# A change to a kernel

A Trainium2 kernel in raw Bass. Each change is traced through the code before it is run; then its result is given, and at the end why.

## The inputs

From the reference program:

~~~python
kernel_name = 'mk_metaformer_d4_conv_nchw512_r4_8f98a1'
~~~

The reference program's inputs, by name, type and shape:

~~~text
x: float32 [2, 128, 48, 48]
L0_conv_gn_w: float32 [128]
L0_conv_gn_b: float32 [128]
L0_conv_qkv_w: float32 [384, 128, 3, 3]
L0_conv_qkv_b: float32 [384]
L0_conv_scale: float32 [8]
L0_conv_out_w: float32 [128, 128, 3, 3]
L0_conv_out_b: float32 [128]
L0_ffn_gate_w: float32 [128, 8]
L0_ffn_w1: float32 [8, 128, 512]
L0_ffn_b1: float32 [8, 512]
L0_ffn_w2: float32 [8, 512, 128]
L0_ffn_b2: float32 [8, 128]
L0_ffn_ln_g: float32 [128]
L0_ffn_ln_b: float32 [128]
L1_conv_Wq: float32 [16, 128]
L1_conv_bq: float32 [16]
L1_conv_Wk: float32 [16, 128]
L1_conv_bk: float32 [16]
L1_conv_Wv: float32 [128, 128]
L1_conv_bv: float32 [128]
L1_ffn_Wr: float32 [128, 8]
L1_ffn_br: float32 [8]
L1_ffn_W1: float32 [8, 128, 512]
L1_ffn_b1: float32 [8, 512]
L1_ffn_W2: float32 [8, 512, 128]
L1_ffn_b2: float32 [8, 128]
L2_conv_conv_w: float32 [32, 128, 1, 1]
L2_conv_conv_b: float32 [32]
L2_conv_conv_k_w: float32 [1, 2, 1, 1]
L2_conv_conv_k_b: float32 [1]
L2_conv_conv_k2_w: float32 [1, 2, 1, 1]
L2_conv_conv_k2_b: float32 [1]
L2_conv_conv_kernel_w: float32 [25, 1, 1, 1]
L2_conv_conv_kernel_b: float32 [25]
L2_conv_conv_kernel2_w: float32 [9, 1, 1, 1]
L2_conv_conv_kernel2_b: float32 [9]
L2_conv_adap_bias: float32 [32]
L2_conv_atrous_bias: float32 [32]
L2_conv_fuse_w: float32 [128, 64, 1, 1]
L2_conv_fuse_b: float32 [128]
L2_ffn_weight: float32 [128, 128]
L2_ffn_bias: float32 [128]
L3_conv_dw_w: float32 [128, 1, 3, 3]
L3_conv_dw_b: float32 [128]
L3_conv_bn1_g: float32 [128]
L3_conv_bn1_b: float32 [128]
L3_conv_bn1_m: float32 [128]
L3_conv_bn1_v: float32 [128]
L3_conv_pw_w: float32 [128, 128, 1, 1]
L3_conv_pw_b: float32 [128]
L3_conv_bn2_g: float32 [128]
L3_conv_bn2_b: float32 [128]
L3_conv_bn2_m: float32 [128]
L3_conv_bn2_v: float32 [128]
L3_ffn_router_w: float32 [128, 8]
L3_ffn_w1: float32 [8, 128, 256]
L3_ffn_w2: float32 [8, 256, 128]
L3_ffn_w3: float32 [8, 128, 256]
~~~

## The kernel

This version passes the check below. Parts that the changes do not touch are left out, as marked.

~~~python
import concourse.bass as bass
from concourse import mybir
from concourse.alu_op_type import AluOpType as ALU
from contextlib import ExitStack
F32 = mybir.dt.float32
F32R = mybir.dt.float32r
BF16 = mybir.dt.bfloat16
I32 = mybir.dt.int32
ACT = mybir.ActivationFunctionType
AX = mybir.AxisListType
ds = bass.ds
B, C, H, W = 2, 128, 48, 48
ROWS = B * H
TR = 8
T = TR * W
# ... lines 16 to 18 left out
NC = NTOK // 128
CH = T // 128
PW = W + 2
PF = W + 4
NH, DH = 8, 16
E = 8
QY, QX = 3, 8
WY, WX = QY + 6, QX + 6
KEYS = WY * WX
NQ = QY * QX
SPI = H // QY
NBLK = W // QX
HG = NH // 2
# ... lines 32 to 34 left out
GROUP = 4
PARTS = 2
JUDGED = C + E
TILES = {top: (top * (NTOK // PARTS) + E * 127) // 128 for top in (1, 2)}
SLOTS = {top: -(-TILES[top] // GROUP) * GROUP for top in (1, 2)}
# ... lines 40 to 43 left out
        self.engine, self.semaphore, self.count = engine, semaphore, 0
# ... lines 45 to 59 left out
    ("earlier", 128), ("tile_number", SLOTS[2]), ("order", E), ("lower", E * E),
# ... lines 61 to 72 left out
class Stage:
    def __init__(self, nc, name):
        self.nc, self.name, self.sems, self.ctx = nc, name, [], ExitStack()
    def sb(self, name, shape, dt=F32):
        return self.ctx.enter_context(self.nc.sbuf_tensor(f"{self.name}_{name}", shape, dt))
    def ps(self, name, shape=(128, 512), dt=F32):
        return self.ctx.enter_context(self.nc.psum_tensor(f"{self.name}_{name}", list(shape), dt))
    def sem(self, name):
# ... lines 81 to 98 left out
def layer_norm(nc, P, name, X, eps, out, loads=()):
    HELD = 4
    with Stage(nc, name) as s:
        rows = s.sb("rows", [128, NC, C])
        stats = s.sb("stats", [128, NC, 6])
        total, apart, squared, var, shifted, inv_var = (s.sb(n, [128, NC]) for n in ("total", "apart", "squared", "var", "shifted", "inv_var"))
        scale, shift = s.sb("scale", [128, NC]), s.sb("shift", [128, NC])
# ... lines 106 to 108 left out
        rows_turned, copied, measured, step, root_in, root_out, scale_ready = map(
            s.sem, ("rows_turned", "copied", "measured", "step", "root_in", "root_out", "scale_ready"))
        normed_by_dve, normed_by_act, turned_back, stored = map(s.sem, ("normed_by_dve", "normed_by_act", "turned_back", "stored"))
        by_dve, by_act = range(CH - 1), range(CH - 1, CH)
        with nc.Block() as block:
            @block.sync
            def _(sp):
                for target, source, arrived in loads:
                    sp.dma_start(target, source).then_inc(arrived, 16)
            @block.tensor
            def _(pe):
                for t in range(NT):
                    if t >= 2:
                        pe.wait_ge(copied, t - 1)
                    for j in range(CH):
                        last = pe.transpose(turned[t % 2][:, j * 128:(j + 1) * 128], chunk(X, t * CH + j), P("identity"))
                    last.then_inc(rows_turned, 1)
                for t in range(NT):
                    pe.wait_ge(normed_by_dve, t + 1)
                    pe.wait_ge(normed_by_act, t + 1)
                    if t >= HELD:
                        pe.wait_ge(stored, t - HELD + 1)
                    for j in range(CH):
                        last = pe.transpose(back[t % HELD][:, j * 128:(j + 1) * 128], normed[t % HELD][:, j, :], P("identity"))
                    last.then_inc(turned_back, 1)
            @block.scalar
            def _(act):
                act.preload_act_table(ACT.Sqrt)
                for t in range(NT):
                    act.wait_ge(rows_turned, t + 1)
                    act.activation(rows[:, t * CH:(t + 1) * CH, :].rearrange("p n c -> p (n c)"), turned[t % 2][:, 0:T], ACT.Copy).then_inc(copied, 1)
                act.wait_ge(root_in, 1)
                act.activation(scale[:, :], inv_var[:, :], ACT.Sqrt).then_inc(root_out, 1)
# ... lines 142 to 156 left out
            def _(dve):
# ... lines 158 to 174 left out
                for t in range(NT):
                    if t >= HELD:
                        dve.wait_ge(turned_back, t - HELD + 1)
                    for j in by_dve:
                        n = t * CH + j
                        last = dve.tensor_scalar(normed[t % HELD][:, j, :], rows[:, n, :], scale[:, n:n + 1], shift[:, n:n + 1], ALU.mult, ALU.add)
                    last.then_inc(normed_by_dve, 1)
def clear_padding(engine, image):
    for row, rows in ((0, 1), (PW - 1, 2), (2 * PW - 1, 1)):
        engine.memset(image[:, row:row + rows, :].bitcast(F32), 0.0)
    for b in range(B):
# ... lines 186 to 192 stand in the diff
        square = s.sb("square", [128, B])
        group = s.sb("group", [128, B, 2])
        var, shifted, inv, rstd, gain, shift, drop = (
            s.sb(n, [128, B]) for n in ("var", "shifted", "inv", "rstd", "gain", "shift", "drop"))
        grouped = s.ps("grouped")
        step, moments_ready, grouped_ready, inv_ready, rstd_ready, affine_ready, weights_split, second_ready = map(
            s.sem, ("step", "moments_ready", "grouped_ready", "inv_ready", "rstd_ready", "affine_ready", "weights_split", "second_ready"))
        side_rounded = s.sem("side_rounded")
# ... lines 201 to 206 stand in the diff
                clear_padding(pool, low)
                pool.wait_ge(tables_loaded, 32)
                for rounded in tables_rounded:
                    last = pool.memset(rounded[:, :, :].bitcast(F32), 0.0)
                last.then_inc(side_rounded, 1)
                pool.wait_ge(side_rounded, 1)
                for rounded, given in zip(tables_rounded, tables):
                    last = pool.tensor_copy(rounded[0:1 + QY + QX, :, :], given[:, :, :])
                last.then_inc(side_rounded, 1)
                pool.wait_ge(side_rounded, 2)
                pool.tensor_scalar(tables_rounded[1][0:1, :, :], P("scale", rows=1).rearrange("p (h a) -> p h a", a=1)
                                   .broadcast_to([1, NH, NQ]), -1.0, None, ALU.mult)
                pool.wait_ge(weights_split, 1)
                pool.tensor_tensor(weights_low, weights, weights_high, ALU.subtract)
            @block.vector
            def _(dve):
# ... lines 223 to 241 left out
                dve.tensor_scalar(shift[:, :], drop[:, :], -1.0, P("gn_b"), ALU.mult, ALU.add).then_inc(affine_ready, 1)
# ... lines 243 to 249 left out
            def _(pe):
                pe.wait_ge(moments_ready, 1)
                pe.matmul(grouped[:, 0:2 * B], P("group_mean"), moments[:, :, :].rearrange("p b s -> p (b s)"),
                          start=True, stop=True).then_inc(grouped_ready, 1)
            @block.scalar
            def _(act):
                act.wait_ge(weights_loaded, 32)
                act.activation(weights_high, weights, ACT.Copy).then_inc(weights_split, 1)
                act.wait_ge(inv_ready, 1)
                act.activation(rstd[:, :], inv[:, :], ACT.Sqrt).then_inc(rstd_ready, 1)
                act.wait_ge(affine_ready, 1)
                act.activation(full[:, H:2 * H, :], XN[:, H:2 * H, :], ACT.Identity, bias=shift[:, 1:2], scale=gain[:, 1:2])
                act.activation(inside(high, 1), XN[:, H:2 * H, :], ACT.Identity, bias=shift[:, 1:2], scale=gain[:, 1:2]).then_inc(second_ready, 1)
def attention_layer(nc, P, high, low, wqkv_high, wqkv_low, wout, masks, query_side, V, Q, K, X):
# ... lines 264 to 267 left out
    with Stage(nc, "l0") as s:
# ... lines 269 to 287 left out
        conv_ready, conv_used, skipped, step = map(s.sem, ("conv_ready", "conv_used", "skipped", "step"))
        squared, summed, inv_ready, factor_ready, scaled = (
            [s.sem(f"{n}{m}") for m in range(2)] for n in ("squared", "summed", "inv_ready", "factor_ready", "scaled"))
        prepared, weights_rounded, weights_split = map(s.sem, ("prepared", "weights_rounded", "weights_split"))
        zeroed = [s.sem(f"zeroed{k}") for k in range(2)]
        queries_loaded = [s.sem(f"queries_loaded{k}") for k in range(2)]
        parts_rounded, parts_split, keys_rounded, keys_split, values_staged = map(
            s.sem, ("parts_rounded", "parts_split", "keys_rounded", "keys_split", "values_staged"))
        scored, exped, v_turned, v_ready, mixed_ready, sums_inverted, own_ready, normed_ready, o_turned, o_stored, strip_rounded, strip_split = map(
            s.sem, ("scored", "exped", "v_turned", "v_ready", "mixed_ready", "sums_inverted", "own_ready", "normed_ready",
# ... lines 298 to 325 left out
        with nc.Block() as block:
            @block.sync
            def _(sp):
                for k in range(STRIPS):
                    if k < 2:
                        sp.wait_ge(zeroed[k], 1)
                    else:
                        sp.wait_ge(scored, (k - 1) * UPS)
                    sp.wait_ge(parts_split, k + 1)
                    for h in range(NH):
                        part = slice(h * DH, (h + 1) * DH)
                        sp.dma_start(queries[k % 2][part, :, h, :].bitcast(F32), parts[k % 2][part, :, :].bitcast(F32)).then_inc(queries_loaded[k % 2], 16)
# ... lines 338 to 377 left out
            def _(pe):
# ... lines 379 to 391 left out
                def score(n):
# ... lines 393 to 398 left out
                    for g in range(2):
                        at = n % UPS * 2 + g
                        target = scores[u][0:KEYS, g * NH * NQ:(g + 1) * NH * NQ]
# ... lines 402 to 430 left out
                def turn(n):
# ... lines 432 to 435 left out
                    for g in range(2):
                        target = turned_o[u][:, 0:2 * HG * NQ].rearrange("c (r g x) -> c r g x", g=2, x=QX)[:, :, g, :]
# ... lines 438 to 515 left out
            def _(dve):
# ... lines 517 to 520 left out
                def invert(m, t):
                    dve.wait_ge(summed[m], t + 1)
                    link(dve.tensor_scalar(factor[m][:, :, :], rows48(lengths[m][:, 0:T]), 1e-6, None, ALU.add))
                    dve.reciprocal(factor[m][:, :, :], factor[m][:, :, :]).then_inc(inv_ready[m], 1)
                def scale(m, t):
# ... lines 526 to 532 left out
                def normalise(n):
# ... lines 534 to 540 left out
                    dve.tensor_tensor(own[u][:, :, :], along(inv[u][:, :], HG),
                                      P("own_head", rows=HG * NQ).rearrange("q (a h) -> q a h", a=1).broadcast_to([HG * NQ, 4, HG]), ALU.mult).then_inc(own_ready, 1)
                    dve.wait_ge(own_ready, n + 1)
                    dve.tensor_tensor(normed[u][:, :, :].rearrange("q g (p h d) -> q (g p) h d", p=2, d=DH),
                                      mix[:, :, 0:VA - 1].rearrange("q r (h d) -> q r h d", d=DH),
                                      own[u][:, :, :].rearrange("q r (h a) -> q r h a", a=1).broadcast_to([HG * NQ, 4, HG, DH]), ALU.mult).then_inc(normed_ready, 1)
# ... lines 547 to 554 left out
                for t in range(NT):
# ... lines 556 to 559 left out
                    if t == NT - 3:
                        dve.memset(queries[0][:, :, :, :].bitcast(F32), 0.0).then_inc(zeroed[0], 1)
# ... lines 562 to 588 left out
def mixture(nc, P, name, X, room, eps, judge, bias, top, renormalise, w_in, w_out, b2, act_func, weights_loaded, loads, slots, slots_cleared, results,
            earlier, ones, second=None, gated_unit=False):
    G = GROUP
    NP = NC // PARTS
    TP = NP // CH
    tiles = TILES[top]
    groups = SLOTS[top] // G
    HID = 256 if gated_unit else 512
    HC = HID // 128
    OWN = w_in.shape[1] // E
    SENT = 1.3 * NP * top
    COST = 1.45 if gated_unit else 1.95
    norm_at = [26.0 * b for b in range(PARTS)]
    sent_at = [24.0 + SENT * b for b in range(PARTS)]
# ... lines 603 to 608 stand in the diff
        tokens = [room[:, :, :].rearrange("p r w -> p (r w)")[:, b * NP * C:(b + 1) * NP * C].rearrange("p (n c) -> p n c", c=C) for b in both]
        others = [s.sb(f"others{b}", [128, NP, C]) for b in both] if top == 2 else None
        stats = [s.sb(f"stats{b}", [128, NP, 6]) for b in both]
        total, apart, squared, var, shifted, inv_var = (
            [s.sb(f"{n}{b}", [128, NP]) for b in both] for n in ("total", "apart", "squared", "var", "shifted", "inv_var"))
        outputs = 2 if second else 1
        rstd, scale, shift = ([[s.sb(f"{n}{m}{b}", [128, NP]) for m in range(outputs)] for b in both] for n in ("rstd", "scale", "shift"))
        logits, below_peak, left, near, place = (
            [s.sb(f"{n}{b}", [128, NP, E]) for b in both] for n in ("logits", "below_peak", "left", "near", "place"))
        pick = [[s.sb(f"pick{k}{b}", [128, NP, E]) for k in range(top)] for b in both]
        peak = [[s.sb(f"peak{k}{b}", [128, NP]) for k in range(top)] for b in both]
        best, behind, summed = ([s.sb(f"{n}{b}", [128, NP]) for b in both] for n in ("best", "behind", "summed"))
# ... lines 621 to 630 left out
        XIN, RING, HELD = 3, 4, 3
# ... lines 632 to 639 left out
        rows_turned, rows_copied, x_turned_ready, xg_ready, own_ready, pre_ready, gate_ready, h_ready, out_ready, y_ready, back_turned, added = map(
            s.sem, ("rows_turned", "rows_copied", "x_turned_ready", "xg_ready", "own_ready", "pre_ready", "gate_ready", "h_ready",
                    "out_ready", "y_ready", "back_turned", "added"))
        measured, root_in, root_out, scale_ready, tokens_ready, kept_ready, picked, ranked, slots_ready, codes_ready, exp_in, exp_out, landed, mixing, step = (
            [s.sem(f"{n}{b}") for b in both] for n in (
                "measured", "root_in", "root_out", "scale_ready", "tokens_ready", "kept_ready", "picked", "ranked", "slots_ready",
                "codes_ready", "exp_in", "exp_out", "landed", "mixing", "step"))
        folded, biased, w_scaled, table_loaded = map(s.sem, ("folded", "biased", "w_scaled", "table_loaded"))
        x_loaded = [s.sem(f"x_loaded{u}") for u in range(XIN)]
        stored = [s.sem(f"stored{u}") for u in range(2)]
        fetched = [[s.sem(f"fetched{b}{i}") for i in range(TP)] for b in both]
# ... lines 651 to 671 left out
        with nc.Block() as block:
            @block.tensor
            def _(pe):
                def part(b):
                    for t in range(TP):
                        yield norm_at[b] + t
                        n = b * TP + t
                        if b > 0 and t == 0:
                            pe.wait_ge(slots_ready[b - 1], top)
# ... lines 681 to 686 left out
                    pe.wait_ge(rows_copied, (b + 1) * TP)
# ... lines 688 to 694 left out
                    for r in range(-2, tiles + 2):
# ... lines 696 to 704 left out
                        if 0 <= r < tiles:
# ... lines 706 to 712 left out
                            last.then_inc(pre_ready, 1)
                        if 0 <= r - 2 < tiles:
# ... lines 715 to 718 left out
                            if n >= 4:
                                pe.wait_ge(y_ready, n - 4 + 1)
                            e = expert(r - 2)
                            for c in range(HC):
                                last = pe.matmul(out[n % 2][:, 0:C], h[(n - 2) % HELD][:, c * 128:(c + 1) * 128],
# ... lines 724 to 730 stand in the diff
                        if n >= 2:
                            pe.wait_ge(added, n - 1)
                        if top == 2:
                            pe.wait_ge(mixing[b], 2 * i + 2)
                        else:
                            pe.wait_ge(fetched[b][i], 16 * CH)
                        for j in range(CH):
                            last = pe.transpose(turned[n % 2][:, j * C:(j + 1) * C], tokens[b][:, i * CH + j, :], P("identity"))
                        last.then_inc(back_turned, 1)
                def fold():
                    yield expert_at[0] - 12
                    pe.wait_ge(*weights_loaded)
# ... lines 743 to 749 left out
            def _(act):
                def part(b):
                    if b == 0:
                        act.preload_act_table(ACT.Sqrt)
                    for t in range(TP):
                        yield norm_at[b] + t + 0.5
                        n = b * TP + t
                        act.wait_ge(rows_turned, n + 1)
                        act.activation(rows[b][:, t * CH:(t + 1) * CH, :].rearrange("p n c -> p (n c)"), turned[n % 2][:, 0:CH * JUDGED], ACT.Copy).then_inc(rows_copied, 1)
                    yield norm_at[b] + 8
                    for m in range(outputs):
                        act.wait_ge(root_in[b], m + 1)
                        act.activation(rstd[b][m][:, :], inv_var[b][:, :] if m == 0 else shifted[b][:, :], ACT.Sqrt).then_inc(root_out[b], 1)
                    for j in range(NP):
# ... lines 764 to 777 stand in the diff
                        if not renormalise:
                            act.activation(below_peak[b][:, :, :], below_peak[b][:, :, :], ACT.Exp).then_inc(exp_out[b], 1)
                        act.activation(behind[b][:, :], behind[b][:, :], ACT.Exp).then_inc(exp_out[b], 1)
                    if b == 0:
                        yield expert_at[0] - 5
                        act.preload_act_table(act_func)
                    for r in range(-2, tiles + 3):
                        yield expert_at[b] + r * COST + 0.1
                        n = b * tiles + r
                        if 0 <= r + 2 < tiles:
                            act.wait_ge(x_turned_ready, n + 2 + 1)
                            if n + 2 >= RING:
                                act.wait_ge(pre_ready, n + 2 - RING + 1)
                            act.activation(xg[(n + 2) % RING][:, :], x_turned[n % 2][:, 0:128], ACT.Copy).then_inc(xg_ready, 1)
                        if 0 <= r < tiles:
                            act.wait_ge(pre_ready, n + 1)
# ... lines 794 to 797 left out
                            else:
                                if n >= HELD:
                                    act.wait_ge(out_ready, n - HELD + 1)
                                for c in range(HC):
                                    last = act.activation(h[n % HELD][:, c * 128:(c + 1) * 128], pre[n % 2][:, c * 128:(c + 1) * 128], act_func,
                                                          bias=own[n % RING][:, HID + c:HID + c + 1])
# ... lines 804 to 810 left out
                def fold():
                    yield expert_at[0] - 9
                    act.wait_ge(folded, 1)
                    for e in range(E):
                        act.activation(w_in[:, e * OWN:e * OWN + HID], w_in[:, e * OWN:e * OWN + HID], ACT.Copy, scale=P("ln_g")).then_inc(w_scaled, 1)
                weave(*[part(b) for b in both], *([fold()] if second else []))
            @block.vector
            def _(dve):
                def part(b):
                    link = Chain(dve, step[b])
                    dve.memset(counted[b][:, NP, :], 0.0)
                    for t in range(TP):
                        yield norm_at[b] + t + 1
                        dve.wait_ge(rows_copied, b * TP + t + 1)
# ... lines 825 to 842 left out
                    dve.wait_ge(root_out[b], outputs)
# ... lines 844 to 856 left out
                    source = logits[b]
                    for k in range(top):
# ... lines 859 to 863 left out
                        if k + 1 < top:
                            link(dve.scalar_tensor_tensor(left[b][:, :, :], pick[b][k][:, :, :], MISSING, source[:, :, :], ALU.mult, ALU.add))
                            source = left[b]
                    if top == 1:
                        dve.tensor_copy(counted[b][:, 0:NP, :], pick[b][0][:, :, :]).then_inc(picked[b], 1)
                    else:
                        dve.tensor_tensor(counted[b][:, 0:NP, :], pick[b][0][:, :, :], pick[b][1][:, :, :], ALU.add).then_inc(picked[b], 1)
# ... lines 871 to 909 left out
                    for r in range(-2, tiles + 2):
                        yield expert_at[b] + r * COST + 0.2
                        n = b * tiles + r
                        if r == -2:
                            dve.wait_ge(codes_ready[b], 1)
                            if b == 0:
                                dve.wait_ge(*weights_loaded)
# ... lines 917 to 920 left out
                        if 0 <= r + 2 < tiles:
                            if n + 2 >= RING:
                                dve.wait_ge(pre_ready, n + 2 - RING + 1)
# ... lines 924 to 926 left out
                        if gated_unit:
                            if 0 <= r < tiles:
                                dve.wait_ge(gate_ready, n + 1)
                                if n >= HELD:
                                    dve.wait_ge(out_ready, n - HELD + 1)
                                dve.tensor_tensor(h[n % HELD][:, :], gated[n % HELD][:, :], pre[n % 2][:, HID:2 * HID], ALU.mult).then_inc(h_ready, 1)
                        elif 0 <= r - 2 < tiles:
                            u, a = b * groups + (r - 2) // G, (r - 2) % G
                            dve.wait_ge(out_ready, n - 2 + 1)
                            if u >= 2:
# ... lines 937 to 948 stand in the diff
                                else:
                                    last = dve.tensor_scalar(tokens[b][:, n, :], tokens[b][:, n, :], weight[b][0][:, n:n + 1], None, ALU.mult)
                            last.then_inc(mixing[b], 1)
                            dve.wait_ge(mixing[b], 2 * i + 1)
                            for n in chunks:
                                last = dve.scalar_tensor_tensor(tokens[b][:, n, :], others[b][:, n, :], weight[b][1][:, n:n + 1], tokens[b][:, n, :], ALU.mult, ALU.add)
                            last.then_inc(mixing[b], 1)
                        if i >= 1:
                            n = b * TP + i - 1
                            dve.wait_ge(back_turned, n + 1)
                            dve.tensor_tensor(tile(X, n), tile(X, n), rows48(turned[n % 2][:, 0:T]), ALU.add).then_inc(added, 1)
                def fold():
                    yield expert_at[0] - 5
# ... lines 962 to 965 left out
            @block.gpsimd
            def _(pool):
                def part(b):
                    yield sent_at[b]
                    if b == 0:
# ... lines 971 to 978 stand in the diff
                    last = (b + 1) * groups
                    pool.wait_ge(landed[b], 16 * NP * top)
                    for u in range(2):
# ... lines 982 to 987 stand in the diff
            @block.sync
# ... lines 989 to 995 stand in the diff
                        if g >= XIN:
                            sp.wait_ge(x_turned_ready, until(g - XIN))
                        sp.dma_start(x_in[g % XIN][:, :, :], of_group(slots[b], i)).then_inc(x_loaded[g % XIN], 16)
                def store(b):
                    for i in range(groups):
                        yield expert_at[b] + (i + 1) * G * COST + 5
                        g = b * groups + i
                        sp.wait_ge(y_ready, until(g))
                        sp.dma_start(of_group(results[b], i), y[g % 2][:, :, :]).then_inc(stored[g % 2], 16)
                for target, source, arrived in loads:
                    sp.dma_start(target, source).then_inc(arrived, 16)
                weave(*[program(b) for b in both for program in (fetch, store)])
def attention(nc, P, XN, X):
    KEYS = H * W
# ... lines 1010 to 1018 left out
    RING = 6
    with Stage(nc, "at") as s:
        q, k = (s.sb(n, [STK, NTOK], F32R) for n in ("q", "k"))
        high = [s.sb(f"high{m}", [128, T], F32R) for m in range(2)]
        v = s.sb("v", [128, NC, VC])
        with ExitStack() as first:
            proj = [first.enter_context(nc.psum_tensor(f"at_proj{m}", [128, 512], F32)) for m in range(2)]
            values = [first.enter_context(nc.psum_tensor(f"at_values{u}", [128, 512], F32)) for u in range(2)]
            projected, copied, proj_used, valued, values_used = map(s.sem, ("projected", "copied", "proj_used", "valued", "values_used"))
            with nc.Block() as block:
                @block.tensor
                def _(pe):
                    for t in range(NT):
                        for m, weights in enumerate(("wq", "wk")):
                            if t:
                                pe.wait_ge(proj_used, 2 * t - 1 + m)
                            pe.matmul(rows48(proj[m][0:128, 0:T]), P(weights), XN[:, t * TR:(t + 1) * TR, :], start=True, stop=True).then_inc(projected, 1)
                        if t >= 2:
                            pe.wait_ge(values_used, t - 1)
                        for j in range(CH):
                            last = pe.matmul(values[t % 2][:, j * C:(j + 1) * C], chunk(XN, t * CH + j), P("wv"), start=True, stop=True)
                        last.then_inc(valued, 1)
                @block.scalar
                def _(act):
                    for t in range(NT):
                        for m, (out, bias) in enumerate(((q, "bq"), (k, "bk"))):
                            act.wait_ge(projected, 2 * t + m + 1)
                            if t:
                                act.wait_ge(proj_used, 2 * t - 1 + m)
                            act.activation(high[m][0:STK, :], proj[m][0:STK, 0:T], ACT.Identity, bias=P(bias, rows=STK))
                            act.activation(out[:, t * T:(t + 1) * T], proj[m][0:STK, 0:T], ACT.Identity, bias=P(bias, rows=STK)).then_inc(copied, 1)
                @block.vector
                def _(dve):
                    dve.memset(v[:, :, C:VC], 1.0)
                    for t in range(NT):
                        for m, (out, bias, low) in enumerate(((q, "bq", LOW_Q), (k, "bk", LOW_K))):
                            rows = slice(low, low + DH)
                            dve.wait_ge(copied, 2 * t + m + 1)
                            dve.scalar_tensor_tensor(out[rows, t * T:(t + 1) * T], proj[m][rows, 0:T], P(bias)[rows, :], high[m][rows, :],
                                                     ALU.add, ALU.subtract).then_inc(proj_used, 1)
                        dve.wait_ge(valued, t + 1)
                        dve.tensor_copy(v[:, t * CH:(t + 1) * CH, 0:C], values[t % 2][:, 0:T].rearrange("p (n c) -> p n c", c=C)).then_inc(values_used, 1)
# ... lines 1061 to 1072 left out
        q_staged, sampled_ready, sampled_used, peaks_ready, peaks_turned, peaks_staged, scored, exped, mixed_ready, normed_ready, mix_turned, added, step = map(
            s.sem, ("q_staged", "sampled_ready", "sampled_used", "peaks_ready", "peaks_turned", "peaks_staged", "scored", "exped",
                    "mixed_ready", "normed_ready", "mix_turned", "added", "step"))
        peak_step, inv_ready = s.sem("peak_step"), s.sem("inv_ready")
# ... lines 1077 to 1083 left out
        with nc.Block() as block:
            @block.gpsimd
            def _(pool):
                pool.tensor_copy(staged[0][:, :], q[:, 0:T]).then_inc(q_staged, 1)
                def stage(g, u, b, after):
                    if after is not None:
                        pool.wait_ge(scored, g * KC + SCORES)
                        pool.tensor_copy(staged[1 - u][:, :], q[:, ds((g + 1) * T, T)]).then_inc(q_staged, 1)
                groups(pool, stage)
# ... lines 1093 to 1146 left out
            def _(act):
                act.preload_act_table(ACT.Exp)
                act.sem_inc(exped, SCORES)
                def body(g, u, b, after):
                    for n in range(KC):
                        act.wait_ge(scored, g * KC + n + 1 + SCORES)
                        act.wait_ge(mixed_ready, g * KC + n + 1)
                        act.activation(probs[n % RING][:, :], scores[n % SCORES][:, 0:T], ACT.Exp).then_inc(exped, 1)
                groups(act, body)
            @block.vector
            def _(dve):
# ... lines 1158 to 1187 left out
                def body(g, u, b, after):
                    before = not (isinstance(g, int) and g == 0)
# ... lines 1190 to 1210 left out
def dynamic_conv(nc, P, XN, X):
    TAPS = 10
    CM = 32
    with Stage(nc, "dc") as s:
# ... lines 1215 to 1219 left out
        bias = s.sb("bias", [128, 1])
# ... lines 1221 to 1228 left out
        zeroed, step, mean_ready, g_pre, g_ready, bias_pre, pre_ready, act_taken, dve_taken, filters_ready, conv_ready, conv_used = map(
            s.sem, ("zeroed", "step", "mean_ready", "g_pre", "g_ready", "bias_pre", "pre_ready", "act_taken", "dve_taken",
                    "filters_ready", "conv_ready", "conv_used"))
# ... lines 1232 to 1236 left out
        with nc.Block() as block:
            @block.gpsimd
            def _(pool):
                pool.memset(F[:, :, :], 0.0).then_inc(zeroed, 1)
                for b in range(B):
                    pool.wait_ge(f_rounded, b + 1)
                    image = slice(b * PF, (b + 1) * PF)
                    pool.tensor_tensor(f_low[:, image, :], F[:, image, :], f_high[:, image, :], ALU.subtract).then_inc(f_split, 1)
# ... lines 1245 to 1270 left out
            def _(act):
                act.preload_act_table(ACT.Relu)
                act.wait_ge(zeroed, 1)
                for t in range(NT):
                    act.wait_ge(pre_ready, t + 1)
                    for j in range(2):
                        target, first = copy_of_f(t, j)
                        last = act.activation(target, rows48(pre[t % 2][j * CM:(j + 1) * CM, 0:T])[:, :, first:W], ACT.Relu,
                                              bias=P("conv_b")[j * CM:(j + 1) * CM, :])
# ... lines 1280 to 1293 left out
            def _(dve):
# ... lines 1295 to 1300 left out
                for t in range(NT):
                    dve.wait_ge(pre_ready, t + 1)
                    for j in range(2, 4):
                        target, first = copy_of_f(t, j)
# ... lines 1305 to 1346 left out
            def _(pe):
                pe.wait_ge(sums_ready, 1)
                pe.matmul(sums_ps[:, 0:2], P("ones"), sums[:, :], start=True, stop=True).then_inc(totals_ready, 1)
                pe.wait_ge(weight_ready, 1)
                with pe.Fori(0, NT // 2) as i:
                    for u in range(2):
                        t = i * 2 + u
                        pe.wait_ge(y_ready, t + 1)
                        pe.matmul(rows48(product[u][:, 0:T]), weight[:, :], tile(U, t), start=True, stop=True).then_inc(product_ready, 1)
            @block.scalar
            def _(act):
                act.preload_act_table(ACT.Sign)
                act.sem_inc(y_ready, FREE)
                act.wait_ge(shifted_ready, 1)
                act.activation(sign[:, :], shifted[:, :], ACT.Sign).then_inc(sign_ready, 1)
                with act.Fori(0, NT // 2) as i:
                    for u in range(2):
                        t = i * 2 + u
                        act.wait_ge(product_ready, t + 1)
                        act.wait_ge(y_used, t + 1)
                        act.activation(y[u][:, :, :], rows48(product[u][:, 0:T]), ACT.Identity, bias=P("b2f")).then_inc(y_ready, 1)
# ... lines 1368 to 1403 left out
def pruned(nc, P, XN, X):
    with Stage(nc, "pr") as s:
# ... lines 1406 to 1410 left out
        shifted, inv, root, gain, shift = (s.sb(n, [128, 2]) for n in ("shifted", "inv", "root", "gain", "shift"))
        peak, keep = (s.sb(n, [128, 2, B]) for n in ("peak", "keep"))
        conv = [s.ps(f"conv{u}") for u in range(2)]
        zeroed, step, padded, inv_ready, root_ready, affine, diagonal_ready, conv_ready, conv_used, acc_ready, h1_ready = map(
            s.sem, ("zeroed", "step", "padded", "inv_ready", "root_ready", "affine", "diagonal_ready", "conv_ready", "conv_used", "acc_ready", "h1_ready"))
        weight_ready, mixed_ready = map(s.sem, ("weight_ready", "mixed_ready"))
        image = lambda tensor, b: tensor[:, b * H:(b + 1) * H, :]
        with nc.Block() as block:
            @block.gpsimd
            def _(pool):
                pool.memset(XP[:, :, :], 0.0).then_inc(zeroed, 1)
            @block.tensor
            def _(pe):
                pe.wait_ge(diagonal_ready, 1)
                pe.wait_ge(padded, 2)
                with pe.Fori(0, TB // 2) as i:
                    for u in range(2):
                        pe.wait_ge(conv_used, i * 2 + (u + 1))
                        for tap in range(9):
                            last = pe.matmul(rows48(conv[u][:, 0:T]), diagonal[:, tap, :],
                                             XP[:, ds(i * (2 * TR) + (PW + u * TR + tap // 3), TR), tap % 3:tap % 3 + W], start=tap == 0, stop=tap == 8)
                        last.then_inc(conv_ready, 1)
                for b in range(B):
                    pe.wait_ge(weight_ready, b + 1)
                    with pe.Fori(0, TB // 2) as i:
                        for u in range(2):
                            pe.wait_ge(conv_used, i * 2 + (TB * (b + 1) + u + 1))
                            pe.matmul(rows48(conv[u][:, 0:T]), weight[:, b, :], tile(H1, i * 2 + (b * TB + u)), start=True, stop=True).then_inc(mixed_ready, 1)
            @block.scalar
            def _(act):
                act.preload_act_table(ACT.Sqrt)
                act.sem_inc(conv_used, FREE)
                act.wait_ge(zeroed, 1)
                for b in range(B):
                    act.activation(XP[:, b * PW + 1:b * PW + 1 + H, 1:1 + W], image(XN, b), ACT.Copy).then_inc(padded, 1)
                act.wait_ge(inv_ready, 1)
                act.activation(root[:, :], inv[:, :], ACT.Sqrt).then_inc(root_ready, 1)
                act.wait_ge(affine, 1)
                with act.Fori(0, TB // 2) as i:
                    for u in range(2):
                        act.wait_ge(conv_ready, i * 2 + (u + 1))
                        act.activation(tile(H1, i * 2 + (TB + u)), rows48(conv[u][:, 0:T]), ACT.Relu, bias=shift[:, 0:1], scale=gain[:, 0:1]).then_inc(conv_used, 1)
                act.wait_ge(acc_ready, 1)
                act.activation(image(H1, 0), acc[:, :, :], ACT.Relu, bias=shift[:, 0:1], scale=gain[:, 0:1]).then_inc(h1_ready, 1)
                with act.Fori(0, NT // 2) as i:
                    for u in range(2):
                        act.wait_ge(mixed_ready, i * 2 + (u + 1))
                        act.activation(tile(H1, i * 2 + u), rows48(conv[u][:, 0:T]), ACT.Relu, bias=shift[:, 1:2], scale=gain[:, 1:2]).then_inc(conv_used, 1)
# ... lines 1459 to 1495 left out
def build(nc, x, params, masks, query_side, wqkv_in, wout_in, w1_0, w2_0, b2_0, w1_1, w2_1, b2_1, w13_3, w2_3, out):
    IN, OUT, BESIDE = E * (512 + 4), E * 512, E * C
    slots, results = ([nc.dram_tensor(f"{n}{b}", (SLOTS[2] * 128, C), F32, kind="Internal").ap() for b in range(PARTS)] for n in ("slots", "results"))
    with ExitStack() as ctx:
# ... lines 1500 to 1505 left out
        zeros = sb("zeros", [128, C])
        earlier, ones = (sb(n, [128, 128], BF16) for n in ("earlier", "ones"))
        loaded, conv_loaded, masks_loaded, loaded_0, loaded_1, loaded_3, slots_cleared = map(
            nc.alloc_semaphore, ("loaded", "conv_loaded", "masks_loaded", "loaded_0", "loaded_1", "loaded_3", "slots_cleared"))
        def P(name, rows=128, first=0, width=None):
            at, w = PARAMS[name]
            return params_sb[0:rows, at + first:at + first + (width or w - first)]
        def images(tensor):
            return tensor[:, :, :].rearrange("p (b r) w -> p b (r w)", b=B)
# ... lines 1515 to 1530 stand in the diff
                    pe.wait_ge(parts_ready, 1)
# ... lines 1532 to 1538 stand in the diff
                    dve.tensor_scalar(parts[:, 0, :], P("gate_0"), P("ln_g"), None, ALU.mult)
                    dve.tensor_scalar(parts[:, 3, :], P("gate_0"), P("ln_b"), None, ALU.mult).then_inc(parts_ready, 1)
                    for layer in (0, 1, 3):
                        dve.tensor_copy(judge[layer][:, 0:C], P("identity"))
                    dve.tensor_copy(earlier[:, :], P("earlier"))
                    dve.tensor_copy(ones[:, :], P("ones"))
                    dve.wait_ge(parts_ready, 1)
                    dve.wait_ge(summed, 1)
                    dve.tensor_copy(router_bias[:, :], sums[:, 3 * E:4 * E])
                    for k, layer in enumerate((0, 1, 3)):
                        dve.scalar_tensor_tensor(judge[layer][:, C:JUDGED], sums[:, k * E:(k + 1) * E], -1.0 / C, parts[:, k, :], ALU.mult, ALU.add)
        with ExitStack() as layer:
            lsb = lambda name, shape, dt=F32, side="left": layer.enter_context(nc.sbuf_tensor(name, shape, dt, side=side))
            flat = lambda w: w[:, :, :].rearrange("p a b -> p (a b)")
            wout = lsb("wout", [128, 9, C])
            masks_sb = lsb("masks_sb", [128, 9, KEYS], F32R)
            query_side_sb = lsb("query_side_sb", [128, NH, NQ], F32R)
            high, low, wqkv_high, wqkv_low = (lsb(name, shape, F32R) for name, shape in (
                ("high", [128, B * PW, PW]), ("low", [128, B * PW, PW]), ("wqkv_high", [128, 9, 3 * C]), ("wqkv_low", [128, 9, 3 * C])))
            with ExitStack() as given:
                wqkv, masks_in, side_in, full = (given.enter_context(nc.sbuf_tensor(name, shape, F32, side="right")) for name, shape in (
                    ("wqkv", [128, 27 * C]), ("masks_in", [1 + QY + QX, 9, KEYS]), ("side_in", [1 + QY + QX, NH, NQ]), ("full", [128, ROWS, W])))
# ... lines 1561 to 1567 stand in the diff
        with ExitStack() as until_3:
            in_b, out_b, beside_b = (until_3.enter_context(nc.sbuf_tensor(n, [128, width], F32)) for n, width in (
                ("in_b", IN), ("out_b", OUT), ("beside_b", BESIDE)))
            mixture(nc, P, "m1", X, U, 1e-5, judge[0], router_bias[:, :], 2, False, in_a[:, :], out_a, beside_a, ACT.Gelu, (loaded_0, 48),
                    [(in_a[:, :], w1_0, loaded_0), (out_a[:, :], w2_0, loaded_0), (beside_a[:, :], b2_0, loaded_0),
                     (in_b[:, :], w1_1, loaded_1), (out_b[:, :], w2_1, loaded_1), (beside_b[:, :], b2_1, loaded_1)],
                    slots, (slots_cleared, 16 * PARTS), results, earlier, ones, second=1e-5)
            layer_norm(nc, P, "ln2", X, 1e-6, U)
            attention(nc, P, U, X)
            mixture(nc, P, "m3", X, U, 1e-5, judge[1], P("br"), 1, False, in_b[:, :], out_b, beside_b, ACT.Gelu, (loaded_1, 48),
                    [(in_a[:, 0:OUT], w13_3, loaded_3), (out_a[:, 0:OUT // 2], w2_3, loaded_3)],
                    slots, (slots_cleared, 16 * PARTS), results, earlier, ones)
# ... lines 1580 to 1587 left out
        with Stage(nc, "store") as s:
            stored = s.sem("stored")
            with nc.Block() as block:
                @block.sync
                def _(sp):
                    sp.dma_start(out.rearrange("b c h w -> c b (h w)"), images(X)).then_inc(stored, 16)
                    sp.wait_ge(stored, 16)
# ... lines 1595 to 1665 left out
def _window_masks():
# ... lines 1667 to 1676 left out
    rows, columns = outside(H, QY, WY), outside(W, QX, WX)
# ... lines 1678 to 1720 left out
~~~

## The check

Each version is built for the chip and then run in the instruction-level simulator with its race detector on. The run must end, and the outputs must be finite and agree with the reference within bounds. A version can fail by a data race, a semaphore race, a deadlock, NaN or inf, wrong values, a read of memory that it has not written, or a refusal by the build. The simulator fills memory that was never written with NaN and refuses most reads of bytes that still belong to an earlier tile.

## Change 1, to the kernel above

~~~diff
--- before.py
+++ after.py
@@ -186,7 +186,7 @@
         for column in (0, PW - 1):
             last = engine.memset(image[:, b * PW + 1:(b + 1) * PW - 1, column:column + 1].bitcast(F32), 0.0)
     return last
-def group_norm(nc, P, XN, high, low, full, weights, weights_high, weights_low, weights_loaded, tables, tables_rounded, tables_loaded):
+def group_norm(nc, P, XN, high, low, full, weights, weights_high, weights_low, weights_loaded, tables, tables_rounded, tables_loaded, clears, cleared):
     with Stage(nc, "gn") as s:
         stats = s.sb("stats", [128, B, TB, 6])
         moments = s.sb("moments", [128, B, 2])
@@ -201,6 +201,10 @@
         def inside(image, b):
             return image[:, b * PW + 1:b * PW + 1 + H, 1:1 + W]
         with nc.Block() as block:
+            @block.sync
+            def _(sp):
+                for target, source in clears:
+                    sp.dma_start(target, source).then_inc(cleared, 16)
             @block.gpsimd
             def _(pool):
                 clear_padding(pool, high)
@@ -603,6 +607,8 @@
     expert_at = [26.0 + SENT + max(SENT, tiles * COST) * b for b in range(PARTS)]
     weights_at = [max(norm_at[b] + 22, min(norm_at[-1] + 25, expert_at[0] - 7)) + b * 0.5 for b in range(PARTS)]
     fetched_at = [at + tiles * COST + 6.0 for at in expert_at]
+    FETCH = [(tiles - 4) * COST] * (PARTS - 1) + [SENT]
+    MOVES = NP * top
     with Stage(nc, name) as s:
         both = range(PARTS)
         rows = [s.sb(f"rows{b}", [128, NP, JUDGED]) for b in both]
@@ -724,7 +730,7 @@
                                                  w_out[:, ds(e * (HC * C) + c * C, C)], start=c == 0, stop=c == HC - 1)
                             last.then_inc(out_ready, 1)
                     for i in range(TP):
-                        yield fetched_at[b] + (i + 1) * SENT / TP + 4
+                        yield fetched_at[b] + (i + 1) * FETCH[b] / TP + 4
                         n = b * TP + i
                         if i == 0:
                             pe.wait_ge(slots_ready[PARTS - 1], top)
@@ -764,14 +770,17 @@
                         yield norm_at[b] + 11 + 0.3 * j
                         if j == 0:
                             act.wait_ge(scale_ready[b], 1)
-                        act.activation(tokens[b][:, j, :], rows[b][:, j, 0:C], ACT.Identity, bias=shift[b][outputs - 1][:, j:j + 1],
-                                       scale=scale[b][outputs - 1][:, j:j + 1]).then_inc(tokens_ready[b], 1)
+                        last = act.activation(tokens[b][:, j, :], rows[b][:, j, 0:C], ACT.Identity, bias=shift[b][outputs - 1][:, j:j + 1],
+                                              scale=scale[b][outputs - 1][:, j:j + 1])
+                        if j % CH == CH - 1:
+                            last.then_inc(tokens_ready[b], 1)
                     if second:
                         yield norm_at[b] + 17
-                        act.wait_ge(tokens_ready[b], NP)
+                        act.wait_ge(tokens_ready[b], TP)
                         for j in range(NP):
-                            act.activation(rows[b][:, j, 0:C], rows[b][:, j, 0:C], ACT.Identity, bias=shift[b][0][:, j:j + 1],
-                                           scale=scale[b][0][:, j:j + 1]).then_inc(kept_ready[b], 1)
+                            last = act.activation(rows[b][:, j, 0:C], rows[b][:, j, 0:C], ACT.Identity, bias=shift[b][0][:, j:j + 1],
+                                                  scale=scale[b][0][:, j:j + 1])
+                        last.then_inc(kept_ready[b], 1)
                     if top == 2:
                         yield weights_at[b]
                         act.wait_ge(exp_in[b], 1)
@@ -937,12 +946,12 @@
                                 dve.wait_ge(stored[u % 2], u // 2 * 16)
                             dve.tensor_tensor(y[u % 2][:, a, :], out[n % 2][:, 0:C], b2[:, ds(expert(r - 2) * C, C)], ALU.add).then_inc(y_ready, 1)
                     for i in range(TP + 1):
-                        yield fetched_at[b] + (i + 1) * SENT / TP + 3
+                        yield fetched_at[b] + (i + 1) * FETCH[b] / TP + 3
                         if i < TP and top == 2:
                             chunks = range(i * CH, (i + 1) * CH)
                             dve.wait_ge(fetched[b][i], 16 * CH * top)
                             if second and i == 0:
-                                dve.wait_ge(kept_ready[b], NP)
+                                dve.wait_ge(kept_ready[b], 1)
                             for n in chunks:
                                 if second:
                                     last = dve.scalar_tensor_tensor(tokens[b][:, n, :], tokens[b][:, n, :], weight[b][0][:, n:n + 1], rows[b][:, n, 0:C], ALU.mult, ALU.add)
@@ -971,8 +980,12 @@
                         pool.wait_ge(*slots_cleared)
                     pool.wait_ge(slots_ready[b], top)
                     for n in range(NP):
-                        pool.wait_ge(tokens_ready[b], n + 1)
+                        if n % CH == 0:
+                            pool.wait_ge(tokens_ready[b], n // CH + 1)
                         for k in range(top):
+                            before = (n * top + k) * (tiles - 4) // MOVES
+                            if b > 0 and before > 0:
+                                pool.wait_ge(pre_ready, (b - 1) * tiles + before)
                             pool.indirect_dma_start(slots[b], bass.IndirectOffsetOnAxis(ap=slot_at[b][k][:, n:n + 1], axis=0), tokens[b][:, n, :],
                                                     None).then_inc(landed[b], 16)
                     yield fetched_at[b]
@@ -982,6 +995,8 @@
                         pool.wait_ge(stored[u], (last + 1 - u) // 2 * 16)
                     for n in range(NP):
                         for k in range(top):
+                            if b < PARTS - 1:
+                                pool.wait_ge(pre_ready, (b + 1) * tiles + (n * top + k) * (tiles - 5) // MOVES)
                             pool.indirect_dma_start((tokens[b] if k == 0 else others[b])[:, n, :], None, results[b],
                                                     bass.IndirectOffsetOnAxis(ap=slot_at[b][k][:, n:n + 1], axis=0)).then_inc(fetched[b][n // CH], 16)
                 weave(*[part(b) for b in both])
@@ -989,7 +1004,7 @@
             def _(sp):
                 def fetch(b):
                     for i in range(groups):
-                        yield expert_at[b] + (i - 2) * G * COST
+                        yield expert_at[b] + max((i - 2) * G, i * 0.1 - 2) * COST
                         g = b * groups + i
                         if i == 0:
                             sp.wait_ge(landed[b], 16 * NP * top)
@@ -1515,16 +1530,12 @@
         with Stage(nc, "given") as s:
             parts = s.sb("parts", [128, 4, E])
             sums = s.ps("sums")
-            params_loaded, zeroed, parts_ready, summed = map(s.sem, ("params_loaded", "zeroed", "parts_ready", "summed"))
+            params_loaded, parts_ready, summed = map(s.sem, ("params_loaded", "parts_ready", "summed"))
             with nc.Block() as block:
                 @block.sync
                 def _(sp):
                     sp.dma_start(params_sb[:, :], params).then_inc(params_loaded, 16)
                     sp.dma_start(images(X), x.rearrange("b c h w -> c b (h w)")).then_inc(loaded, 16)
-                    sp.wait_ge(zeroed, 1)
-                    for b in range(PARTS):
-                        sp.dma_start(slots[b].rearrange("(a p) c -> p a c", p=128),
-                                     zeros[:, :].rearrange("p (a c) -> p a c", a=1).broadcast_to([128, SLOTS[2], C])).then_inc(slots_cleared, 16)
                     sp.wait_ge(loaded, 16)
                 @block.tensor
                 def _(pe):
@@ -1532,7 +1543,7 @@
                     pe.matmul(sums[:, 0:4 * E], P("ones"), parts[:, :, :].rearrange("p k e -> p (k e)"), start=True, stop=True).then_inc(summed, 1)
                 @block.vector
                 def _(dve):
-                    dve.memset(zeros[:, :], 0.0).then_inc(zeroed, 1)
+                    dve.memset(zeros[:, :], 0.0)
                     dve.wait_ge(params_loaded, 16)
                     dve.tensor_copy(parts[:, 1, :], P("gate_1"))
                     dve.tensor_copy(parts[:, 2, :], P("gate_3"))
@@ -1561,7 +1572,9 @@
                 layer_norm(nc, P, "ln0", X, 1e-6, U, loads=[(wqkv[:, :], wqkv_in, conv_loaded), (flat(wout), wout_in, conv_loaded),
                                                             (masks_in[:, :, :], masks, masks_loaded), (side_in[:, :, :], query_side, masks_loaded)])
                 group_norm(nc, P, U, high, low, full, wqkv[:, :], flat(wqkv_high), flat(wqkv_low), conv_loaded,
-                           (masks_in, side_in), (masks_sb, query_side_sb), masks_loaded)
+                           (masks_in, side_in), (masks_sb, query_side_sb), masks_loaded,
+                           [(slots[b].rearrange("(a p) c -> p a c", p=128), zeros[:, :].rearrange("p (a c) -> p a c", a=1).broadcast_to([128, SLOTS[2], C]))
+                            for b in range(PARTS)], slots_cleared)
             Q, K = (lsb(n, [128, ROWS, W], F32, side="right") for n in ("Q", "K"))
             attention_layer(nc, P, high, low, wqkv_high, wqkv_low, wout, masks_sb, query_side_sb, U, Q, K, X)
         in_a, out_a, beside_a = sb("in_a", [128, IN]), sb("out_a", [128, OUT]), sb("beside_a", [128, BESIDE])
~~~

### Trace

1. The hunks, in order.
- `group_norm` gains `clears, cleared`; a sync program issues one DMA per entry, each `then_inc(cleared, 16)`.
- `FETCH` and `MOVES` are added; the PE and DVE yields use `FETCH[b]` in place of `SENT`.
- ACT increments `tokens_ready[b]` once per `CH` chunks and waits for `TP`; `kept_ready[b]` rises once, and DVE waits for 1.
- Pool scatter: coarser `tokens_ready` wait, new `pre_ready` wait for b > 0.
- Pool gather: new `pre_ready` wait for b < PARTS - 1.
- SP `fetch`: new yield time.
- Stage "given": `zeroed`, its wait and the clearing DMAs leave; the memset of `zeros` stays, and the call passes the clears with `slots_cleared`.

2. Constants. ROWS = 96, T = 384, CH = 3, NTOK = 96 × 48 = 4608, NC = 36, NP = 18, TP = 6. TILES[1] = (2304 + 1016) // 128 = 25, TILES[2] = (4608 + 1016) // 128 = 43; SLOTS 28 and 44, groups 7 and 11. `weave` is left out; the yields are read as sort keys fixing each engine's program order.

3. Clearing DMAs. Does anything still order the memset of `zeros` before the read? The memset is in the block of stage "given"; the read is two blocks later, after `layer_norm` "ln0". Stage exit is left out. Printed lines depend on a block end ordering engine writes: `judge`, `earlier` and `tables_rounded` are written with no increment and read in later blocks. No printed DVE line after the memset touches `zeros`. `zeros` lives in `ctx`, so it is allocated at the call. The DMA shapes are unchanged. The count is 2 × 16 = 32, equal to `(slots_cleared, 16 * PARTS)`, waited by `pool.wait_ge(*slots_cleared)` before the first scatter. `slots_cleared` comes from `nc.alloc_semaphore`, outside the stage, and no wait on it stood in "given" before either. `sp.wait_ge(loaded, 16)` remains.

4. `tokens_ready`. Increments come at j = 2, 5, …, 17: six, equal to TP. Pool at n = 0 waits 1 (j = 2 done), n = 9 waits 4 (j = 11), n = 15 waits 6 (j = 17). Chunks j = 0, 1 carry no increment. The Trainium skill, PSUM — Partial Sum Buffer, says ScalarE's queue is a strict FIFO and that an increment attached to an engine instruction fires on its completion; it warns only against a trailing nop, and here the increment sits on an activation. ACT's `wait_ge(tokens_ready[b], TP)` still stands between the reads of `rows[b]` and the in-place rewrite. `kept_ready[b]` reaches 1 on j = 17 and DVE waits 1. Other users of these semaphores, if any, are in lines left out.

5. Times, top = 2, COST 1.95: SENT = 46.8, tiles × COST = 83.85, sent_at = [24, 70.8], expert_at = [72.8, 156.65], fetched_at = [162.65, 246.5], FETCH = [76.05, 46.8]. Pool order: scatter 0, scatter 1, gather 0, gather 1.

6. Scatter 1 waits `pre_ready` ≥ (2n + k) × 39 // 36: 1 at (0, 1), 19 at (9, 0), 37 at (17, 1), all tiles of part 0 (≤ 43). Do those tiles need anything behind this wait? They need `landed[0]` (scatter 0, earlier on Pool), `x_loaded` from SP `fetch(0)`, and ACT and DVE steps keyed before 156.65. Part 1's normalising steps on ACT and DVE are keyed 26 to about 51; their tokens do not need Pool. On SP, `fetch(1)` at i = 0 waits `landed[1]`; everything behind it stalls until scatter 1 ends.

7. SP order. The new key is max(4i − 8, 0.1i − 2): −2, −1.9, 0, 4, … For b = 1: 152.75, 152.95, 156.65. `fetch(0)` i = 10 is at 72.8 + 32 × 1.95 = 135.2, ahead of them, so all inputs of part 0 are issued first. `store(0)` i is at 77.8 + 7.8(i + 1): i = 8 at 148 precedes; i = 9 (155.8) and i = 10 follow. Tile count 37 needs DVE past `stored[u % 2]`: PE tile r waits `y_ready` n − 3, so tile 36 needs y up to tile 32, group 8, needing store 6, keyed 132.4. That precedes the `landed[1]` wait, so no cycle forms. For b = 0, the keys 68.9, 69.1, 72.8 keep i ascending. `fetch(1)` i = 0 (g = 11) waits `until(8)`, i = 2 waits `until(10)`; PE turns tile r + 2 at key r, part 0's last turn at r = 40, which needs y of tile 37, group 9, store 7. All earlier on SP. `until` is left out.

8. Gather 0 waits `pre_ready` ≥ 43 + (2n + k) × 38 // 36: 43 first, 62 at (9, 0), 43 + 36 = 79 last. Chunk group i ends at move 6i + 5, so the targets beyond 43 are 5, 11, 17, 24, 30, 36. DVE blocks on `fetched[0][i]` at 162.65 + 12.675(i + 1) + 3 = 178.3, 191, 203.7, 216.4, 229, 241.7, i.e. after part-1 trips r = 11, 17, 24, 30, 37, 43 (key 156.85 + 1.95r). PE blocks on `mixing[0]` one unit later. Every needed tile is issued six or more trips ahead of the block. Store 10 of part 0 (163.6), which Pool needs through `stored[u]`, waits only part-0 `y_ready`; SP ahead of it at `fetch(1)` i = 2 was cleared in step 7.

9. Gated unit, COST 1.45, taking top = 2: expert_at = [72.8, 135.15], fetched_at[0] = 141.15, FETCH[0] = 56.55. DVE blocks at 153.6, …, 200.7: r = 12 against 5, r = 45 against 36. `fetch(1)` i = 0 is at 132.25; stores at 77.8 + 5.8(i + 1) precede it up to i = 8, beyond the store 6 that tile 36 needs. The margin holds.

10. top = 1: tiles 25, MOVES 18, SENT 23.4, expert_at = [49.4, 98.15], sent_at[1] = 47.4, fetched_at[0] = 104.15, FETCH[0] = 40.95. Scatter 1 targets n × 21 // 18, last 19; `fetch(0)` i = 6 is at 80.6, stores 0 to 4 (≤ 93.4) precede `fetch(1)` at 94.25. Does ACT issue tokens of part 1 before part 0's experts? Keys 37 to 42.1 against 45.6: yes. Gather targets 25 + 20n // 18: chunk groups end at 2, 5, 8, 12, 15, 18. PE blocks on `fetched[0][i]` at 108.15 + 6.825(i + 1): 115 (r = 8) to 149.1 (r = 26). Each target is met by tiles issued earlier.

11. Do the new `pre_ready` waits race? It has one incrementer, PE, by 1 in order, and the largest targets, 79 and 43, lie under 86 and 50. Does the later key disturb `turned[n % 2]`? The back-turns keep `added` n − 1 and `slots_ready[PARTS - 1]`. Order across parts: part 0's last DVE step (i = 6) is at 165.65 + 7 × 12.675 = 254.4, part 1's first at 249.5 + 7.8 = 257.3; gated 210.1 against 214.3; top = 1, 154.9 against 155.9 + 3.9. PE: 242.7 against 258.3. `added` and `back_turned` keep ascending n.

12. Weighing. No printed line yields a cycle, a miscount or an unordered access. The riskiest new access is the DMA read of `zeros` without `zeroed`, ordered by the block ends between "given" and "gn"; its completion is closed by `pool.wait_ge(*slots_cleared)`. The next is the deadlock margin of the `pre_ready` waits, positive in all three mixtures. The forecast is a pass.

Verdict before the run: it passes the check (chance of passing: 80 in 100).

### Result

The version passed the check. It also gave the right result on a Trainium2 chip.

## Why change 1 passed

A near version failed with a data race:

~~~text
PsumBankConflict: PSUM bank conflict (core 0): PE WRITE(m3_turned1) and the earlier DVE READ(m3_turned1) both use PSUM bank 1, partitions 0-31, and nothing orders them: the earlier instruction is DVE instruction #1755 and engine PE is only synchronized with DVE instructions through #1754.
Prior Instruction I-23929 : DVE TensorTensor wait:S[m3_back_turned]>=6 out=[dt.float32@X_set+1920:[[4608, 128], [1, 384]]] in=[dt.float32@X_set+1920:[[4608, 128], [1, 384]], dt.float32@m3_turned1_set:[[512, 128], [1, 384]]] op=AluOpType.add  update:S[m3_added]++1
[cut]
~~~

From that version to this one:

~~~diff
--- before.py
+++ after.py
@@ -608,5 +608,5 @@
     weights_at = [max(norm_at[b] + 22, min(norm_at[-1] + 25, expert_at[0] - 7)) + b * 0.5 for b in range(PARTS)]
     fetched_at = [at + tiles * COST + 6.0 for at in expert_at]
-    FETCH = [tiles * COST] * (PARTS - 1) + [SENT]
+    FETCH = [(tiles - 4) * COST] * (PARTS - 1) + [SENT]
     MOVES = NP * top
     with Stage(nc, name) as s:
@@ -997,5 +997,5 @@
                         for k in range(top):
                             if b < PARTS - 1:
-                                pool.wait_ge(pre_ready, (b + 1) * tiles + (n * top + k) * (tiles - 2) // MOVES)
+                                pool.wait_ge(pre_ready, (b + 1) * tiles + (n * top + k) * (tiles - 5) // MOVES)
                             pool.indirect_dma_start((tokens[b] if k == 0 else others[b])[:, n, :], None, results[b],
                                                     bass.IndirectOffsetOnAxis(ap=slot_at[b][k][:, n:n + 1], axis=0)).then_inc(fetched[b][n // CH], 16)
~~~

The fragile place is `added`. PE's back-turn n waits `pe.wait_ge(added, n - 1)` before overwriting `turned[n % 2]`. That count means "add n − 2 is done" only if DVE issues its adds in ascending n across both parts. The rule comes from the code; the yield keys set the order (`weave` is not printed and is read as sorting by key).

In "m3" (top = 1, tiles = 25), `fetched_at` is [104.15, 152.9]. Part 1's first add (i = 1, n = 6) is keyed 155.9 + 2 × 3.9 = 163.7. With `(tiles - 4) * COST` = 40.95, part 0's last add (n = 5) is keyed 107.15 + 7 × 6.825 = 154.925, ahead of it.

The near version's `tiles * COST` = 48.75 gives 107.15 + 7 × 8.125 = 164.025, after 163.7. Add 6 then brings `added` to 6 before add 5 runs, and the write to `turned[1]`, back-turn n = 7, which waits `added` ≥ 6, is released. The other differing line, Pool's `pre_ready` target, moves no yield key. The message names add 5: `back_turned>=6`, `X_set+1920` = 5 × 384, DVE #1755, with PE synchronized only through #1754. The Trainium skill, PSUM — Partial Sum Buffer, says two engines on one bank and quadrant at once raise a collision error; no chip run of the near version is shown.

The trace in hindsight. The forecast was right. Step 11 decided it by checking ascending n for `added`; step 12 ranked other risks higher.

Step 7, "y up to tile 32, group 8, needing store 6": `pre_ready` rises before that trip's `y_ready` wait, so trip 35 binds: tile 31, group 7, store 5. Step 9 repeats "store 6". Step 7, "needs y of tile 37": trip 40's wait of 37 covers tiles 0 to 36 only, and the turn is not printed; the left-out lines 696 to 704, where it fits, stand ahead of that wait, so there trip 39 binds: tile 35, group 8, store 6. Step 9, "r = 45": the last trip is 44. Step 3, `tables_rounded` "written with no increment": its memsets and copies end in `then_inc(side_rounded, 1)`; only the closing `tensor_scalar` has none.

Steps 2, 3 and 7 rested on left-out `weave`, stage exit and `until`; step 9 guessed top = 2. The run found no race on `zeros` and no deadlock.

To carry over. When a change moves the keys that interleave two parts' programs on one engine and both parts increment one counting semaphore, compute the key of the first part's last increment and the second part's first increment for each call's `top`, `tiles` and `COST`. A wait such as `added` ≥ n − 1 guards the PSUM buffer only while that order ascends.
